# A change to a kernel

A Trainium2 kernel in raw Bass. Each change is traced through the code before it is run; then its result is given, and at the end why.

## The inputs

The reference program's inputs, by name, type and shape:

~~~text
x: float32 [8, 64, 64, 96]
L0_conv_in_proj_w: float32 [384, 96]
L0_conv_conv_w: float32 [192, 1, 3, 3]
L0_conv_conv_b: float32 [192]
L0_conv_x_proj_w: float32 [4, 38, 192]
L0_conv_dt_proj_w: float32 [4, 192, 6]
L0_conv_dt_proj_b: float32 [4, 192]
L0_conv_A_logs: float32 [768, 16]
L0_conv_Ds: float32 [768]
L0_conv_ln_g: float32 [192]
L0_conv_ln_b: float32 [192]
L0_conv_out_proj_w: float32 [96, 192]
L1_conv_W1: float32 [384, 96]
L1_conv_b1: float32 [384]
L1_conv_W2: float32 [96, 384]
L1_conv_b2: float32 [96]
L1_conv_coef: float32 [384, 3]
~~~

## The kernel

This version passes the check below. Parts that the changes do not touch are left out, as marked.

~~~python
from contextlib import ExitStack
import numpy as np
import concourse.bass as bass
from concourse import mybir
ALU = mybir.AluOpType
ACT = mybir.ActivationFunctionType
AX = mybir.AxisListType
F32 = mybir.dt.float32
F32R = mybir.dt.float32r
NB = 8
HW = 64
L = HW * HW
C = 96
ND = 192
NS = 16
NK = 4
NR = 6
HID = 384
PADW = HW + 2
TC = 1024
NCH = L // TC
NG = 4
NJ = 3
class Queue:
    def __init__(self, sem):
        self.sem = sem
        self.n = 0
        self.items = []
        self.waited = {}
    def wait(self, *marks):
        for m in marks:
            if m is None:
                continue
            sem, count = m
            if self.waited.get(sem.num, 0) < count:
                self.waited[sem.num] = count
                self.items.append((0, sem, count))
    def op(self, fn, *marks):
        self.wait(*marks)
        self.n += 1
        self.items.append((1, fn, self.sem, 1))
        return (self.sem, self.n)
    def emit(self, eng):
        for it in self.items:
            if it[0] == 0:
                eng.wait_ge(it[1], it[2])
            elif it[0] == 2:
                eng.preload_act_table_set("natural_log_exp_and_others")
            else:
                it[1](eng).then_inc(it[2], it[3])
class DmaRing:
    def __init__(self, queue, sems):
        self.queue = queue
        self.sems = sems
        self.counts = [0] * len(sems)
        self.i = 0
    def dma(self, out, in_, *marks):
        k = self.i % len(self.sems)
        self.i += 1
        if self.counts[k]:
            self.queue.wait((self.sems[k], self.counts[k]))
        self.queue.wait(*marks)
        self.counts[k] += 16
        self.queue.items.append((1, lambda e: e.dma_start(out, in_), self.sems[k], 16))
        return (self.sems[k], self.counts[k])
    def drain(self):
        for s, c in zip(self.sems, self.counts):
            if c:
                self.queue.wait((s, c))
class Phase:
    def __init__(self, nc, ctx, name):
        def sem(x):
            return ctx.enter_context(nc.semaphore(f"{name}_{x}"))
        self.nc = nc
        self.pe, self.ve, self.ac, self.po, self.sp = (Queue(sem(x)) for x in ("pe", "ve", "ac", "po", "sp"))
        self.ld = DmaRing(self.sp, [sem(f"ld{i}") for i in range(6)])
        self.st = DmaRing(self.sp, [sem(f"st{i}") for i in range(6)])
    def run(self):
        self.ld.drain()
        self.st.drain()
        with self.nc.Block() as block:
            @block.sync
            def _(e):
                self.sp.emit(e)
            @block.tensor
            def _(e):
                self.pe.emit(e)
            @block.vector
            def _(e):
                self.ve.emit(e)
            @block.scalar
            def _(e):
                self.ac.emit(e)
            @block.gpsimd
            def _(e):
                self.po.emit(e)
def pre_phase(nc, P, T, S):
    win, cwr, cb, gmat, eps = (T(n, s) for n, s in (
        ("win", [C, 2 * ND]), ("cwr", [C, 9, ND]), ("cb", [C, 2]), ("gmat", [C, C]), ("eps", [C, 1])))
    wtap = T("wtap", [C, 9, ND])
    m_w = [P.ld.dma(win[:], S["winT"]), P.ld.dma(cwr[:], S["cwr"]), P.ld.dma(cb[:], S["cb"]),
           P.ld.dma(gmat[:], S["gmat"])]
    m_eps = P.ve.op(lambda e: e.memset(eps[:], 1e-5))
    m_tap = None
    for t in range(9):
        m_tap = P.ve.op(lambda e, t=t: e.tensor_tensor(wtap[:, t, :], win[:, 0:ND], cwr[:, t, :], ALU.mult), *m_w)
    xt = [T(f"xt{i}", [C, L]) for i in range(2)]
    xp = [T(f"xp{i}", [C, PADW, PADW]) for i in range(2)]
    xs = [T(f"xs{i}", [C, 2048]) for i in range(4)]
    st = T("st", [C, 8, 6])
    mv = T("mv", [C, 8])
    ps = S["psum"]
    m_pad = [P.po.op(lambda e, i=i: e.memset(xp[i][:], 0.0)) for i in range(2)]
    xt_free = [None, None]
    xp_free = [None, None]
    ps_free = [None] * 8
    xs_free = [None] * 4
    mv_free = None
    pi = xi = 0
    for b in range(NB):
        s = b % 2
        m_x = P.ld.dma(xt[s][:], S["xT"][b], xt_free[s])
        for i in range(8):
            m = P.ve.op(lambda e, i=i, s=s: e.bn_stats(st[:, i, :], xt[s][:, i * 512:(i + 1) * 512]), m_x)
        m = P.ve.op(lambda e: e.bn_aggr(mv[:, 0:2], st[:].rearrange("p a b -> p (a b)")), m, mv_free)
        m = P.ve.op(lambda e: e.scalar_tensor_tensor(mv[:, 1:2], mv[:, 0:1], mv[:, 0:1], mv[:, 1:2], ALU.mult, ALU.add), m)
        g = pi % 8
        pi += 1
        m = P.pe.op(lambda e, g=g: e.matmul(ps[g][0:C, 0:2], gmat[:], mv[:, 0:2], start=True, stop=True),
                    m, m_w[3], ps_free[g])
        m = ps_free[g] = P.ve.op(lambda e, g=g: e.tensor_copy(mv[:, 2:4], ps[g][0:C, 0:2]), m)
        m = P.ve.op(lambda e: e.scalar_tensor_tensor(mv[:, 4:5], mv[:, 2:3], mv[:, 2:3], mv[:, 3:4], ALU.mult, ALU.subtract), m)
        m = P.ac.op(lambda e: e.activation(mv[:, 5:6], mv[:, 4:5], ACT.Ln, bias=eps[:], scale=-1.0), m, m_eps)
        m = P.ac.op(lambda e: e.activation(mv[:, 6:7], mv[:, 5:6], ACT.Exp, scale=-0.5), m)
        m = P.ve.op(lambda e: e.scalar_tensor_tensor(mv[:, 7:8], mv[:, 2:3], -1.0, mv[:, 6:7], ALU.mult, ALU.mult), m)
        m_n = P.ac.op(lambda e, s=s: e.activation(
            xp[s][:, 1:HW + 1, 1:HW + 1], xt[s][:].rearrange("p (h w) -> p h w", w=HW),
            ACT.Identity, bias=mv[:, 7:8], scale=mv[:, 6:7]), m, m_pad[s], xp_free[s])
        xt_free[s] = m_n
        mv_free = m_n
        for q in range(2):
            for kind in range(2):
                for half in range(2):
                    x = xi % 4
                    xi += 1
                    for r in range(4):
                        h0 = (q * 4 + r) * 8
                        g = pi % 8
                        pi += 1
                        def mm(e, g=g, s=s, h0=h0, half=half, kind=kind):
                            if kind == 1:
                                return e.matmul(ps[g][0:C, :], win[:, ND + half * C:ND + (half + 1) * C],
                                                xp[s][:, h0 + 1:h0 + 9, 1:HW + 1], start=True, stop=True)
                            for t in range(9):
                                i = e.matmul(ps[g][0:C, :], wtap[:, t, half * C:(half + 1) * C],
                                             xp[s][:, h0 + t // 3:h0 + t // 3 + 8, t % 3:t % 3 + HW],
                                             start=(t == 0), stop=(t == 8))
                            return i
                        m = P.pe.op(mm, m_n, m_tap, ps_free[g])
                        if r == 0:
                            P.ac.wait(xs_free[x])
                        bias = cb[:, half:half + 1] if kind == 0 else 0.0
                        m = ps_free[g] = P.ac.op(lambda e, g=g, x=x, r=r, bias=bias: e.activation(
                            xs[x][:, r * 512:(r + 1) * 512], ps[g][0:C, :], ACT.Silu, bias=bias), m, *m_w)
                        last_pe = (P.pe.sem, P.pe.n)
                    dst = S["xa"] if kind == 0 else S["sz"]
                    xs_free[x] = P.st.dma(dst[b, half, :, q * 2048:(q + 1) * 2048], xs[x][:], m)
        xp_free[s] = last_pe
    P.run()
def scan_phase(nc, P, T, S):
    wx = T("wx", [C, NK, 2, C])
    dtw = T("dtw", [38, NK * ND])
    dtb = T("dtb", [C, NK * 2])
    ndtb = T("ndtb", [C, NK * 2])
    ds = T("ds", [C, 2, NK])
    dsum = T("dsum", [C, 2])
    c20 = T("c20", [C, 1])
    am = T("am", [128, NK * 2 * NJ * NG])
    selbf = T("selbf", [C, 8, 128])
    selb = T("selb", [C, 8, 128], F32R)
    seld = T("seld", [C, NJ, 128])
    sely = T("sely", [128, 32])
    m_c = [P.ld.dma(wx[:], S["wx"]), P.ld.dma(dtw[32:38, :], S["dtw"]), P.ld.dma(dtb[:], S["dtb"]),
           P.ld.dma(ds[:], S["ds"]), P.ld.dma(am[:], S["alog"]), P.ld.dma(selbf[:], S["selb"]),
           P.ld.dma(seld[:], S["seld"]), P.ld.dma(sely[:], S["sely"])]
    P.ac.items.append((2,))
    m = P.ac.op(lambda e: e.activation(am[:], am[:], ACT.Exp), *m_c)
    m_am = P.ac.op(lambda e: e.mul(am[:], am[:], -1.0), m)
    m_sel = P.ve.op(lambda e: e.tensor_copy(selb[:], selbf[:]), *m_c)
    m_c20 = P.ve.op(lambda e: e.memset(c20[:], 20.0))
    m_nb = P.ve.op(lambda e: e.tensor_scalar(ndtb[:], dtb[:], -1.0, 20.0, ALU.mult, ALU.add))
    m_ds = P.ve.op(lambda e: e.tensor_reduce(dsum[:], ds[:], AX.X, ALU.add))
    u = T("u", [C, 2, L])
    ya = T("ya", [C, 2, L])
    rep = T("rep", [128, NG, 2, TC])
    NRING = 4
    dlr = T("dlr", [128, NRING, TC])
    dur = T("dur", [128, NRING, TC])
    NE, NH, NC_ = 3, 3, 4
    E = T("E", [128, NE, TC])
    H = T("H", [128, NH, TC])
    HC = T("HC", [128, NC_, TC])
    dl = T("dl", [C, TC])
    dlu = T("dlu", [C, TC])
    sx = T("sx", [C, TC], F32R)
    dts = T("dts", [38, TC])
    car = T("car", [128, 2 * NJ * NG])
    psum = S["psumall"]
    stage = [psum[:, 0:1024], psum[:, 1024:2048]]
    dbu = psum[:, 2048:3072]
    yps = psum[:, 3072:4096]
    free = {}
    stage_n = [0]
    def view(t, k, half, t0):
        if k % 2 == 0:
            return t[:, half, t0:t0 + TC]
        return t[:, half, :].rearrange("p (h w) -> p w h", w=HW)[:, t0 // HW:(t0 + TC) // HW, :]
    def viewn(t, k, half, t0, n):
        if k % 2 == 0:
            return t[:, half, t0:t0 + n]
        return t[:, half, :].rearrange("p (h w) -> p w h", w=HW)[:, t0 // HW:(t0 + n) // HW, :]
    def shaped(ap, k):
        return ap if k % 2 == 0 else ap.rearrange("p (w h) -> p w h", h=HW)
    def next_stage():
        i = stage_n[0] % 2
        stage_n[0] += 1
        return i, free.get(("stage", i))
    steps = [(b, k, ci, half) for b in range(NB) for k in range(NK) for ci in range(NCH) for half in range(2)]
    m_u = {}
    m_yinit = {}
    ring_n = [0]
    rep_ready = {}
    rep_used = {}
    slots = {}
    last_u_read = [None]
    u_reads = []
    def t_of(k, ci):
        return TC * (ci if k < 2 else NCH - 1 - ci)
    def load_u(b):
        m_u[b] = [P.ld.dma(u[:, h, :], S["xa"][b, h], *u_reads) for h in range(2)]
    def prep(n):
        b, k, ci, half = steps[n]
        t0 = t_of(k, ci)
        st = {}
        def xproj():
            i, fr = next_stage()
            def mm(e):
                for sub in range(2):
                    for h in range(2):
                        r = e.matmul(stage[i][0:C, sub * 512:(sub + 1) * 512], wx[:, k, h, :],
                                     viewn(u, k, h, t0 + sub * 512, 512), start=(h == 0), stop=(h == 1))
                return r
            m = P.pe.op(mm, fr, *m_u[b], *m_c)
            u_reads.append(m)
            md = P.ac.op(lambda e: e.copy(dts[32:38, :], stage[i][32:38, :]), m, free.get("dts"))
            ms = P.ac.op(lambda e: e.copy(sx[:], stage[i][0:C, :]), m, free.get("sx"))
            mv = P.ve.op(lambda e: e.tensor_tensor(sx[64:96, :], stage[i][64:96, :], sx[64:96, :], ALU.subtract), ms, md)
            free[("stage", i)] = mv
            st_sx[0] = mv
            st_dts[0] = md
        def reps(g):
            def f():
                for c in range(2):
                    i, fr = next_stage()
                    def mm(e, i=i, c=c):
                        for sub in range(2):
                            r = e.matmul(stage[i][:, sub * 512:(sub + 1) * 512], selb[:, 2 * g + c, :],
                                         sx[:, sub * 512:(sub + 1) * 512], start=True, stop=True)
                        return r
                    m = P.pe.op(mm, fr, st_sx[0], m_sel)
                    free["sx"] = m
                    mr = P.ac.op(lambda e, i=i, c=c: e.copy(rep[:, g, c, :], stage[i][:]), m,
                                 rep_used.get((g, c)))
                    free[("stage", i)] = mr
                    rep_ready[(g, c)] = mr
            return f
        def dt():
            i, fr = next_stage()
            def mm(e):
                for sub in range(2):
                    r = e.matmul(stage[i][0:C, sub * 512:(sub + 1) * 512],
                                 dtw[32:38, k * ND + half * C:k * ND + (half + 1) * C],
                                 dts[32:38, sub * 512:(sub + 1) * 512], start=True, stop=True)
                return r
            m = P.pe.op(mm, fr, st_dts[0], *m_c)
            free["dts"] = m
            kk = k * 2 + half
            m1 = P.ac.op(lambda e: e.activation(dlu[:], stage[i][0:C, :], ACT.Relu, bias=ndtb[:, kk:kk + 1], scale=-1.0),
                         m, free.get("dlu"), m_nb)
            m1 = P.ac.op(lambda e: e.activation(dlu[:], dlu[:], ACT.Exp, bias=c20[:], scale=-1.0), m1, m_c20)
            m1 = P.ac.op(lambda e: e.activation(dlu[:], dlu[:], ACT.Ln, bias=1.0), m1)
            st["ln"] = m1
            st["i"] = i
        def dlm():
            i = st["i"]
            kk = k * 2 + half
            m = P.ve.op(lambda e: e.scalar_tensor_tensor(dl[:], stage[i][0:C, :], dtb[:, kk:kk + 1], dlu[:], ALU.add, ALU.max),
                        st["ln"], free.get("dl"))
            free[("stage", i)] = m
            st["dl"] = m
        def dlum():
            m = P.po.op(lambda e: e.tensor_tensor(shaped(dlu[:], k), shaped(dl[:], k), view(u, k, half, t0), ALU.mult),
                        st["dl"], *m_u[b])
            u_reads.append(m)
            st["dlu"] = m
        def bc(j):
            def f():
                r = ring_n[0] % NRING
                ring_n[0] += 1
                slots[(n, j)] = r
                for (src, dst, key, mk) in ((dl, dlr, "dl", st["dl"]), (dlu, dur, "dlu", st["dlu"])):
                    i, fr = next_stage()
                    def mm(e, i=i, src=src):
                        for sub in range(2):
                            x = e.matmul(stage[i][:, sub * 512:(sub + 1) * 512], seld[:, j, :],
                                         src[:, sub * 512:(sub + 1) * 512], start=True, stop=True)
                        return x
                    m = P.pe.op(mm, fr, mk)
                    free[key] = m
                    ma = P.ac.op(lambda e, i=i, dst=dst: e.copy(dst[:, r, :], stage[i][:]), m,
                                 free.get((key, "ring", r)))
                    free[("stage", i)] = ma
                    slots[(n, j, key)] = ma
            return f
        parts = [[] for _ in range(12)]
        if half == 0:
            parts[0].append(xproj)
        parts[1].append(dt)
        parts[3].append(dlm)
        parts[4].append(dlum)
        parts[7].append(bc(0))
        parts[9].append(bc(1))
        parts[10].append(bc(2))
        if half == 0:
            parts[3].append(reps(0))
            parts[6].append(reps(1))
            parts[8].append(reps(2))
            parts[11].append(reps(3))
        return parts
    st_sx = [None]
    st_dts = [None]
    def unit(n, g, j, un):
        b, k, ci, half = steps[n]
        r = slots[(n, j)]
        ae = ((k * 2 + half) * NJ + j) * NG + g
        cc = (half * NJ + j) * NG + g
        e_, h_, c_ = un % NE, un % NH, un % NC_
        m_e = P.ac.op(lambda e: e.activation(E[:, e_, :], dlr[:, r, :], ACT.Exp, scale=am[:, ae:ae + 1]),
                      slots[(n, j, "dl")], free.get(("E", e_)), m_am)
        if g == NG - 1:
            free[("dl", "ring", r)] = m_e
        m = P.ve.op(lambda e: e.tensor_tensor(dbu, dur[:, r, :], rep[:, g, 0, :], ALU.mult),
                    slots[(n, j, "dlu")], rep_ready[(g, 0)], free.get("dbu"))
        if g == NG - 1:
            free[("dlu", "ring", r)] = m
        rep_used[(g, 0)] = m
        init = 0.0 if ci == 0 else car[:, cc:cc + 1]
        if k < 2:
            def scan(e):
                return e.tensor_tensor_scan(H[:, h_, :], E[:, e_, :], dbu, init, ALU.mult, ALU.add)
            last = TC - 1
        else:
            def scan(e):
                return e.tensor_tensor_scan(H[:, h_, ::-1], E[:, e_, ::-1], dbu[:, ::-1], init, ALU.mult, ALU.add)
            last = 0
        m_h = P.ve.op(scan, m, m_e, free.get(("H", h_)), free.get(("Hcar", h_)), free.get(("car", cc)))
        free["dbu"] = m_h
        free[("E", e_)] = m_h
        free[("HH", h_)] = m_h
        m_p = P.po.op(lambda e: e.tensor_tensor(HC[:, c_, :], H[:, h_, :], rep[:, g, 1, :], ALU.mult),
                      m_h, rep_ready[(g, 1)], free.get(("HC", c_)))
        rep_used[(g, 1)] = m_p
        free[("H", h_)] = m_p
        if ci < NCH - 1:
            carries.append((h_, cc, last, m_h))
        group.append((c_, j, m_p))
        if j == NJ - 1:
            items = list(group)
            group.clear()
            def mm(e, items=items):
                for sub in range(2):
                    for (c, jj, _) in items:
                        x = e.matmul(yps[32 * jj:32 * jj + 32, sub * 512:(sub + 1) * 512], sely[:],
                                     HC[:, c, sub * 512:(sub + 1) * 512], start=(g == 0), stop=(g == NG - 1))
                return x
            m = P.pe.op(mm, m_p, free.get("yps") if g == 0 else None)
            for (c, _, _) in items:
                free[("HC", c)] = m
            free["ydone"] = m
    group = []
    carries = []
    def carry():
        while carries:
            h_, cc, last, m_h = carries.pop(0)
            m = P.ac.op(lambda e, h_=h_, cc=cc, last=last: e.copy(car[:, cc:cc + 1], H[:, h_, last:last + 1]), m_h)
            free[("car", cc)] = m
            free[("Hcar", h_)] = m
    def yadd(n, done):
        b, k, ci, half = steps[n]
        t0 = t_of(k, ci)
        m = P.ve.op(lambda e: e.tensor_tensor(view(ya, k, half, t0), view(ya, k, half, t0), shaped(yps[0:C, :], k), ALU.add),
                    done, *m_yinit[b])
        free["yps"] = m
        return m
    load_u(0)
    for part in prep(0):
        for f in part:
            f()
    un = 0
    m_out = []
    pend = None
    for n, (b, k, ci, half) in enumerate(steps):
        nxt = prep(n + 1) if n + 1 < len(steps) and steps[n + 1][0] == b else None
        first = (k, ci, half) == (0, 0, 0)
        for x in range(12):
            g, j = divmod(x, NJ)
            unit(n, g, j, un)
            un += 1
            if x == 1 and pend is not None:
                pend()
                pend = None
            if first and x == 2:
                m_yinit[b] = [P.ac.op(lambda e, h=h: e.activation(ya[:, h, :], u[:, h, :], ACT.Copy, scale=dsum[:, h:h + 1]),
                                      *m_u[b], *m_out, m_ds) for h in range(2)]
                u_reads.extend(m_yinit[b])
            if nxt:
                for f in nxt[x]:
                    f()
            if len(carries) > 1 or (carries and x == 11):
                keep = [] if x == 11 else [carries.pop()]
                carry()
                carries.extend(keep)
        last_of_b = (k, ci, half) == (NK - 1, NCH - 1, 1)
        if last_of_b:
            m = yadd(n, free["ydone"])
            m_out = [P.st.dma(S["ya"][b, h], ya[:, h, :], m) for h in range(2)]
            if b + 1 < NB:
                load_u(b + 1)
                u_reads.clear()
                for part in prep(n + 1):
                    for f in part:
                        f()
        else:
            pend = lambda n=n, done=free["ydone"]: yadd(n, done)
    P.run()
def post_phase(nc, P, T, S):
    jm = T("jm", [C, C])
    lng = T("lng", [C, 2])
    lnb = T("lnb", [C, 2])
    eps = T("eps2", [C, 1])
    wo = T("wo", [C, 2, C])
    w1t = T("w1t", [C, HID])
    w1n = T("w1n", [128, 3, C])
# ... lines 454 to 463 left out
    mt = T("mt", [C, C])
    m_c = [P.ld.dma(a[:], S[n]) for a, n in ((jm, "jmat"), (lng, "lng"), (lnb, "lnb"), (wo, "woT"), (w1t, "w1T"),
                                             (w1n, "w1n"), (b1, "b1"), (w2t, "w2T"), (co, "coef"), (b2, "b2"),
                                             (ut, "upT"), (dn, "dnT"), (g2, "gmat2"))]
    m_k = [P.ve.op(lambda e: e.memset(eps[:], 1e-5)), P.ve.op(lambda e: e.memset(one[:], 1.0))]
    for m3 in range(3):
        m_k.append(P.ve.op(lambda e, m3=m3: e.tensor_scalar(w2s[:, m3, :], w2t[:, m3, :], co[:, m3, 2:3], None, ALU.mult), *m_c))
        m_k.append(P.ve.op(lambda e, m3=m3: e.tensor_scalar(w2c[:, m3, :], w2t[:, m3, :], co[:, m3, 1:2], None, ALU.mult)))
    ps = S["psum"]
    ps_free = [None] * 8
    pi = [0]
    def bank():
        g = pi[0] % 8
        pi[0] += 1
        return g, ps_free[g]
    g, fr = bank()
    def mm(e, g=g):
        for m3 in range(3):
            x = e.matmul(ps[g][0:C, 0:C], w1n[:, m3, :], w2c[:, m3, :], start=(m3 == 0), stop=(m3 == 2))
        return x
    m = P.pe.op(mm, *m_k, *m_c)
    m_mt = ps_free[g] = P.ve.op(lambda e, g=g: e.tensor_copy(mt[:], ps[g][0:C, 0:C]), m)
    y = T("y", [C, 2, L])
# ... lines 487 to 501 left out
    free = {}
    flip = [0]
    def evac(fn_a, fn_v, *marks):
        flip[0] += 1
        if flip[0] % 2:
            return P.ac.op(fn_a, *marks)
        return P.ve.op(fn_v, *marks)
    def copy2(dst, src, *marks):
        return evac(lambda e: e.copy(dst, src), lambda e: e.tensor_copy(dst, src), *marks)
    for b in range(NB):
        m_y = [P.ld.dma(y[:, h, :], S["ya"][b, h], free.get("y")) for h in range(2)]
        m_x1 = P.ld.dma(x1[:].rearrange("p w c -> p (w c)"), S["xh"][b], free.get("x1"))
        m_yd = None
        for q in range(8):
            s = q % 2
            sl = slice(q * 512, (q + 1) * 512)
            m_z = [P.ld.dma(sz[:, s, h, :], S["sz"][b, h, :, sl], free.get(("sz", s))) for h in range(2)]
            g, fr = bank()
            def mm(e, g=g, sl=sl):
                for h in range(2):
                    x = e.matmul(ps[g][0:C, :], jm[:], y[:, h, sl], start=(h == 0), stop=(h == 1))
                return x
            m = P.pe.op(mm, fr, *m_y, *m_c)
            for h in range(2):
                m = P.ve.op(lambda e, g=g, h=h, sl=sl: e.tensor_tensor(y[:, h, sl], y[:, h, sl], ps[g][0:C, :], ALU.subtract), m)
            ps_free[g] = m
            m = P.ac.op(lambda e, s=s, sl=sl: e.activation(sq[:, s, :, :], y[:, :, sl], ACT.Square), m, free.get(("sq", s)))
            g, fr = bank()
            def mm2(e, g=g, s=s):
                for h in range(2):
                    x = e.matmul(ps[g][0:C, :], jm[:], sq[:, s, h, :], start=(h == 0), stop=(h == 1))
                return x
            m = free[("sq", s)] = P.pe.op(mm2, fr, m)
            m = P.ac.op(lambda e, g=g, s=s: e.activation(rs[:, s, :], ps[g][0:C, :], ACT.Ln, bias=eps[:]), m, *m_k,
                        free.get(("rs", s)))
            ps_free[g] = m
            m = P.ac.op(lambda e, s=s: e.activation(rs[:, s, :], rs[:, s, :], ACT.Exp, scale=-0.5), m)
            for h in range(2):
                mh = P.ve.op(lambda e, h=h, s=s, sl=sl: e.tensor_tensor(y[:, h, sl], y[:, h, sl], rs[:, s, :], ALU.mult), m)
            free[("rs", s)] = mh
            for h in range(2):
                m = P.ac.op(lambda e, h=h, sl=sl: e.activation(y[:, h, sl], y[:, h, sl], ACT.Identity,
                                                               bias=lnb[:, h:h + 1], scale=lng[:, h:h + 1]), mh)
            for h in range(2):
                m_yd = P.po.op(lambda e, h=h, s=s, sl=sl: e.tensor_tensor(y[:, h, sl], y[:, h, sl], sz[:, s, h, :], ALU.mult),
                               m, *m_z)
            free[("sz", s)] = m_yd
        yv = y[:].rearrange("p a (h w) -> p a w h", w=HW)
        for w0 in range(0, HW, 4):
            g, fr = bank()
            def mm(e, g=g, w0=w0):
                for w in range(4):
                    for h in range(2):
                        x = e.matmul(ps[g][0:64, w * C:(w + 1) * C], yv[:, h, w0 + w, :], wo[:, h, :],
                                     start=(h == 0), stop=(h == 1))
                return x
            m = P.pe.op(mm, fr, m_yd)
            free["y"] = m
            m = ps_free[g] = P.ve.op(lambda e, g=g, w0=w0: e.tensor_tensor(
                x1[:, w0:w0 + 4, :], x1[:, w0:w0 + 4, :],
                ps[g][0:64, 0:4 * C].rearrange("p (w c) -> p w c", c=C), ALU.add), m, m_x1)
        m_x = m
        xsq = t1[0:64, 0:HW * C].rearrange("p (w c) -> p w c", c=C)
        ma = P.ac.op(lambda e: e.activation(xsq, x1[:], ACT.Square), m_x, free.get("t1"))
        m1 = P.ve.op(lambda e: e.tensor_reduce(s12[:, 0, :], x1[:].rearrange("p w c -> p c w"), AX.X, ALU.add), m_x,
                     free.get("s12"))
        m2 = P.ve.op(lambda e: e.tensor_reduce(s12[:, 1, :], xsq.rearrange("p w c -> p c w"), AX.X, ALU.add), ma)
        m_t1 = m2
        g, fr = bank()
        def mm(e, g=g):
            for i in range(2):
                x = e.matmul(ps[g][0:C, i:i + 1], s12[:, i, :], one[:, 0:1], start=True, stop=True)
            return x
        m = free["s12"] = P.pe.op(mm, fr, m1, m2)
        m = ps_free[g] = P.ve.op(lambda e, g=g: e.tensor_copy(cm[:, 0:2], ps[g][0:C, 0:2]), m, free.get("cm"))
        g, fr = bank()
        m = P.pe.op(lambda e, g=g: e.matmul(ps[g][0:C, 0:2], g2[:], cm[:, 0:2], start=True, stop=True), fr, m)
# ... lines 579 to 585 left out
        g, fr = bank()
        def mm(e, g=g):
            for i in range(3):
                x = e.matmul(ps[g][:, i:i + 1], w1t[:, i * 128:(i + 1) * 128], cm[:, 7:8], start=True, stop=True)
            return x
# ... lines 591 to 594 left out
        g, fr = bank()
        def mm(e, g=g):
            for i in range(3):
                x = e.matmul(ps[g][0:1, 0:C], vv[:, i:i + 1], w2t[:, i, :], start=(i == 0), stop=(i == 2))
            return x
# ... lines 600 to 603 left out
            def mm(e, g=g, c0=c0):
                for i in range(4):
                    x = e.matmul(ps[g][0:64, i * 128:(i + 1) * 128], x1[:, :, c0 + i], ut[:], start=True, stop=True)
                return x
# ... lines 608 to 616 left out
            def mm(e, g=g, h0=h0):
                for i in range(4):
                    x = e.matmul(ps[g][0:C, i * 128:(i + 1) * 128], t1v[:, :, h0 + i], ut[:], start=True, stop=True)
                return x
# ... lines 621 to 634 left out
            def mm(e, g=g, q=q, hh=hh):
                for i in range(4):
                    for m3 in range(3):
                        e.matmul(ps[g][:, i * C:(i + 1) * C], hs[:, hh, m3, i * 128:(i + 1) * 128], w2s[:, m3, :],
                                 start=(m3 == 0), stop=False)
                    x = e.matmul(ps[g][:, i * C:(i + 1) * C], xu[:, q % 3, i * 128:(i + 1) * 128], mts[:],
                                 start=False, stop=True)
                return x
# ... lines 643 to 649 left out
            def mm(e, g=g, c0=c0):
                for i in range(8):
                    x = e.matmul(ps[g][:, i * 64:(i + 1) * 64], t2[:, :, c0 + i], dn[:], start=True, stop=True)
                return x
# ... lines 654 to 658 left out
            def mm(e, g=g, c0=c0):
                e.matmul(ps[g][0:64, :], dn[:], t3[:, c0 * 64:(c0 + 8) * 64], start=True, stop=False)
                return e.matmul(ps[g][0:64, :], one[0:1, :], cr[0:1, c0:c0 + 8].unsqueeze(2).to_broadcast([1, 8, 64]),
                                start=False, stop=True)
# ... lines 663 to 669 left out
CONSTS = ["gmat", "gmat2", "jmat", "selb", "seld", "sely", "upT", "dnT"]
def build_program(nc, S):
    with ExitStack() as top:
        psum = top.enter_context(nc.psum_tensor("psum", [128, 4096], F32))
        S["psumall"] = psum
        S["psum"] = [psum[:, i * 512:(i + 1) * 512] for i in range(8)]
        for name, shape in (("xa", [NB, 2, C, L]), ("sz", [NB, 2, C, L]), ("ya", [NB, 2, C, L])):
            S[name] = nc.dram_tensor(f"scr_{name}", shape, F32, kind="Internal").ap()
        for name, phase in (("pre", pre_phase), ("scan", scan_phase), ("post", post_phase)):
            with ExitStack() as ctx:
                def T(n, shape, dt=F32):
                    return ctx.enter_context(nc.sbuf_tensor(n, shape, dt))
                phase(nc, Phase(nc, ctx, name), T, S)
# ... lines 683 to 687 left out
    selb = np.zeros((C, 8, 128), f)
# ... lines 689 to 693 left out
    seld = np.zeros((C, 3, 128), f)
# ... lines 695 to 698 left out
    def mask(edge):
        r = np.ones(128)
        r[33:96] = 0
        r[32] = r[96] = edge
        return r
    def operator(edge):
        return np.real(np.fft.ifft(np.fft.fft(np.eye(128), axis=0) * mask(edge)[:, None], axis=0))
# ... lines 706 to 741 left out
def kernel(**inputs):
# ... lines 743 to 747 left out
    arrays, S = {}, {}
    for name, a in data.items():
        arrays[f"in_{name}"] = a
        S[name] = nc.dram_tensor(f"in_{name}", a.shape, mybir.dt.from_np(a.dtype), kind="ExternalInput").ap()
    S["out"] = nc.dram_tensor("out_0_dram", (NB, HW, HW * C), F32, kind="ExternalOutput").ap()
# ... lines 753 to 756 left out
~~~

## The check

Each version is built for the chip and then run in the instruction-level simulator with its race detector on. The run must end, and the outputs must be finite and agree with the reference within bounds. A version can fail by a data race, a semaphore race, a deadlock, NaN or inf, wrong values, a read of memory that it has not written, or a refusal by the build. The simulator fills memory that was never written with NaN and refuses most reads of bytes that still belong to an earlier tile. The race detector takes semaphore waits and drains, with what follows from them, as order. Queue order serves between TensorE's matmuls and transposes, except in the row-tile case below; on another engine it does not order a compute instruction's write after an earlier compute instruction's read, whatever the distance. It also counts as data races, when nothing orders them, two engines on one PSUM bank and 32-partition quadrant, reads included; two matmuls from different row tiles of one tiling mode into one bank and quadrant; and two Pool instructions in which different Q7 cores both read or both write the same 16 partitions, the cores being counted from each operand's start partition. A wait on an engine's compute instruction covers its earlier compute instructions. Most reads of SBUF or PSUM bytes last written under another tensor's name are refused, padding included.

## Change 1, to the kernel above

~~~diff
--- before.py
+++ after.py
@@ -21,6 +21,16 @@
 NCH = L // TC
 NG = 4
 NJ = 3
+YLAG = 3
+FILL = ["x_pe", "x_ac", "x_ve", "dt_pe", "dt_ac", "dt_ve", "dt_po", "rep0_pe", "rep0_ac", "bc0_pe", "bc0_ac",
+        "bc1_pe", "bc1_ac", "bc2_pe", "bc2_ac", "rep1_pe", "rep1_ac"]
+PLAN_NEW_CHUNK = [(0, "x_pe"), (1, "x_ac"), (2, "x_ve dt_pe"), (3, "dt_ac"), (4, "dt_ve dt_po"), (6, "rep0_pe"),
+                  (7, "rep0_ac bc0_pe"), (8, "bc0_ac"), (9, "rep1_pe"), (10, "rep1_ac bc1_pe"),
+                  (11, "bc1_ac bc2_pe"), (12, "bc2_ac rep2_pe"), (13, "rep2_ac"), (15, "rep3_pe"), (16, "rep3_ac")]
+PLAN_SAME_CHUNK = [(4, "dt_pe"), (5, "dt_ac"), (6, "dt_ve dt_po"), (8, "bc0_pe"), (9, "bc0_ac"),
+                   (10, "bc1_pe"), (11, "bc1_ac bc2_pe"), (12, "bc2_ac")]
+PLAN_NEXT_IMAGE = [(7, "x_pe"), (8, "x_ac"), (9, "x_ve dt_pe"), (10, "dt_ac"), (11, "dt_ve dt_po rep0_pe rep0_ac bc0_pe bc0_ac bc1_pe bc1_ac bc2_pe"),
+                   (12, "bc2_ac rep1_pe"), (13, "rep1_ac rep2_pe"), (14, "rep2_ac"), (15, "rep3_pe"), (16, "rep3_ac")]
 class Queue:
     def __init__(self, sem):
         self.sem = sem
@@ -176,27 +186,27 @@
     dsum = T("dsum", [C, 2])
     c20 = T("c20", [C, 1])
     am = T("am", [128, NK * 2 * NJ * NG])
-    selbf = T("selbf", [C, 8, 128])
     selb = T("selb", [C, 8, 128], F32R)
     seld = T("seld", [C, NJ, 128])
     sely = T("sely", [128, 32])
+    rep = T("rep", [128, NG, 2, TC])
+    selbf = rep[0:C, 0, 0, :].rearrange("p (a b) -> p a b", b=128)
     m_c = [P.ld.dma(wx[:], S["wx"]), P.ld.dma(dtw[32:38, :], S["dtw"]), P.ld.dma(dtb[:], S["dtb"]),
-           P.ld.dma(ds[:], S["ds"]), P.ld.dma(am[:], S["alog"]), P.ld.dma(selbf[:], S["selb"]),
+           P.ld.dma(ds[:], S["ds"]), P.ld.dma(am[:], S["alog"]), P.ld.dma(selbf, S["selb"]),
            P.ld.dma(seld[:], S["seld"]), P.ld.dma(sely[:], S["sely"])]
     P.ac.items.append((2,))
     m = P.ac.op(lambda e: e.activation(am[:], am[:], ACT.Exp), *m_c)
     m_am = P.ac.op(lambda e: e.mul(am[:], am[:], -1.0), m)
-    m_sel = P.ve.op(lambda e: e.tensor_copy(selb[:], selbf[:]), *m_c)
+    m_sel = P.ve.op(lambda e: e.tensor_copy(selb[:], selbf), *m_c)
     m_c20 = P.ve.op(lambda e: e.memset(c20[:], 20.0))
     m_nb = P.ve.op(lambda e: e.tensor_scalar(ndtb[:], dtb[:], -1.0, 20.0, ALU.mult, ALU.add))
     m_ds = P.ve.op(lambda e: e.tensor_reduce(dsum[:], ds[:], AX.X, ALU.add))
     u = T("u", [C, 2, L])
     ya = T("ya", [C, 2, L])
-    rep = T("rep", [128, NG, 2, TC])
     NRING = 4
     dlr = T("dlr", [128, NRING, TC])
     dur = T("dur", [128, NRING, TC])
-    NE, NH, NC_ = 3, 3, 4
+    NE, NH, NC_ = 3, 3, 6
     E = T("E", [128, NE, TC])
     H = T("H", [128, NH, TC])
     HC = T("HC", [128, NC_, TC])
@@ -230,9 +240,8 @@
     m_yinit = {}
     ring_n = [0]
     rep_ready = {}
-    rep_used = {}
+    rep_used = {(0, 0): m_sel}
     slots = {}
-    last_u_read = [None]
     u_reads = []
     def t_of(k, ci):
         return TC * (ci if k < 2 else NCH - 1 - ci)
@@ -242,7 +251,8 @@
         b, k, ci, half = steps[n]
         t0 = t_of(k, ci)
         st = {}
-        def xproj():
+        kk = k * 2 + half
+        def x_pe():
             i, fr = next_stage()
             def mm(e):
                 for sub in range(2):
@@ -250,31 +260,34 @@
                         r = e.matmul(stage[i][0:C, sub * 512:(sub + 1) * 512], wx[:, k, h, :],
                                      viewn(u, k, h, t0 + sub * 512, 512), start=(h == 0), stop=(h == 1))
                 return r
-            m = P.pe.op(mm, fr, *m_u[b], *m_c)
-            u_reads.append(m)
-            md = P.ac.op(lambda e: e.copy(dts[32:38, :], stage[i][32:38, :]), m, free.get("dts"))
-            ms = P.ac.op(lambda e: e.copy(sx[:], stage[i][0:C, :]), m, free.get("sx"))
-            mv = P.ve.op(lambda e: e.tensor_tensor(sx[64:96, :], stage[i][64:96, :], sx[64:96, :], ALU.subtract), ms, md)
-            free[("stage", i)] = mv
-            st_sx[0] = mv
-            st_dts[0] = md
-        def reps(g):
-            def f():
-                for c in range(2):
-                    i, fr = next_stage()
-                    def mm(e, i=i, c=c):
-                        for sub in range(2):
-                            r = e.matmul(stage[i][:, sub * 512:(sub + 1) * 512], selb[:, 2 * g + c, :],
-                                         sx[:, sub * 512:(sub + 1) * 512], start=True, stop=True)
-                        return r
-                    m = P.pe.op(mm, fr, st_sx[0], m_sel)
-                    free["sx"] = m
-                    mr = P.ac.op(lambda e, i=i, c=c: e.copy(rep[:, g, c, :], stage[i][:]), m,
-                                 rep_used.get((g, c)))
-                    free[("stage", i)] = mr
-                    rep_ready[(g, c)] = mr
-            return f
-        def dt():
+            st["x"] = i, P.pe.op(mm, fr, *m_u[b], *m_c)
+            u_reads.append(st["x"][1])
+        def x_ac():
+            i, m = st["x"]
+            st_x["dts"] = P.ac.op(lambda e: e.copy(dts[32:38, :], stage[i][32:38, :]), m, free.get("dts"))
+            st["sx"] = P.ac.op(lambda e: e.copy(sx[:], stage[i][0:C, :]), m, free.get("sx"))
+        def x_ve():
+            i, _ = st["x"]
+            m = P.ve.op(lambda e: e.tensor_tensor(sx[64:96, :], stage[i][64:96, :], sx[64:96, :], ALU.subtract),
+                        st["sx"], st_x["dts"])
+            free[("stage", i)] = st_x["sx"] = m
+        def rep_pe(g):
+            for c in range(2):
+                i, fr = next_stage()
+                def mm(e, i=i, c=c):
+                    for sub in range(2):
+                        r = e.matmul(stage[i][:, sub * 512:(sub + 1) * 512], selb[:, 2 * g + c, :],
+                                     sx[:, sub * 512:(sub + 1) * 512], start=True, stop=True)
+                    return r
+                m = P.pe.op(mm, fr, st_x["sx"], m_sel)
+                free["sx"] = m
+                st[("rep", g, c)] = i, m
+        def rep_ac(g):
+            for c in range(2):
+                i, m = st[("rep", g, c)]
+                mr = P.ac.op(lambda e, i=i, c=c: e.copy(rep[:, g, c, :], stage[i][:]), m, rep_used.get((g, c)))
+                free[("stage", i)] = rep_ready[(g, c)] = mr
+        def dt_pe():
             i, fr = next_stage()
             def mm(e):
                 for sub in range(2):
@@ -282,63 +295,50 @@
                                  dtw[32:38, k * ND + half * C:k * ND + (half + 1) * C],
                                  dts[32:38, sub * 512:(sub + 1) * 512], start=True, stop=True)
                 return r
-            m = P.pe.op(mm, fr, st_dts[0], *m_c)
-            free["dts"] = m
-            kk = k * 2 + half
-            m1 = P.ac.op(lambda e: e.activation(dlu[:], stage[i][0:C, :], ACT.Relu, bias=ndtb[:, kk:kk + 1], scale=-1.0),
-                         m, free.get("dlu"), m_nb)
-            m1 = P.ac.op(lambda e: e.activation(dlu[:], dlu[:], ACT.Exp, bias=c20[:], scale=-1.0), m1, m_c20)
-            m1 = P.ac.op(lambda e: e.activation(dlu[:], dlu[:], ACT.Ln, bias=1.0), m1)
-            st["ln"] = m1
-            st["i"] = i
-        def dlm():
-            i = st["i"]
-            kk = k * 2 + half
-            m = P.ve.op(lambda e: e.scalar_tensor_tensor(dl[:], stage[i][0:C, :], dtb[:, kk:kk + 1], dlu[:], ALU.add, ALU.max),
-                        st["ln"], free.get("dl"))
-            free[("stage", i)] = m
-            st["dl"] = m
-        def dlum():
-            m = P.po.op(lambda e: e.tensor_tensor(shaped(dlu[:], k), shaped(dl[:], k), view(u, k, half, t0), ALU.mult),
-                        st["dl"], *m_u[b])
-            u_reads.append(m)
-            st["dlu"] = m
-        def bc(j):
-            def f():
-                r = ring_n[0] % NRING
-                ring_n[0] += 1
-                slots[(n, j)] = r
-                for (src, dst, key, mk) in ((dl, dlr, "dl", st["dl"]), (dlu, dur, "dlu", st["dlu"])):
-                    i, fr = next_stage()
-                    def mm(e, i=i, src=src):
-                        for sub in range(2):
-                            x = e.matmul(stage[i][:, sub * 512:(sub + 1) * 512], seld[:, j, :],
-                                         src[:, sub * 512:(sub + 1) * 512], start=True, stop=True)
-                        return x
-                    m = P.pe.op(mm, fr, mk)
-                    free[key] = m
-                    ma = P.ac.op(lambda e, i=i, dst=dst: e.copy(dst[:, r, :], stage[i][:]), m,
-                                 free.get((key, "ring", r)))
-                    free[("stage", i)] = ma
-                    slots[(n, j, key)] = ma
-            return f
-        parts = [[] for _ in range(12)]
-        if half == 0:
-            parts[0].append(xproj)
-        parts[1].append(dt)
-        parts[3].append(dlm)
-        parts[4].append(dlum)
-        parts[7].append(bc(0))
-        parts[9].append(bc(1))
-        parts[10].append(bc(2))
-        if half == 0:
-            parts[3].append(reps(0))
-            parts[6].append(reps(1))
-            parts[8].append(reps(2))
-            parts[11].append(reps(3))
-        return parts
-    st_sx = [None]
-    st_dts = [None]
+            free["dts"] = m = P.pe.op(mm, fr, st_x["dts"], *m_c)
+            st["dt"] = i, m
+        def dt_ac():
+            i, m = st["dt"]
+            m = P.ac.op(lambda e: e.activation(dlu[:], stage[i][0:C, :], ACT.Relu, bias=ndtb[:, kk:kk + 1], scale=-1.0),
+                        m, free.get("dlu"), m_nb)
+            m = P.ac.op(lambda e: e.activation(dlu[:], dlu[:], ACT.Exp, bias=c20[:], scale=-1.0), m, m_c20)
+            st["ln"] = P.ac.op(lambda e: e.activation(dlu[:], dlu[:], ACT.Ln, bias=1.0), m)
+        def dt_ve():
+            i, _ = st["dt"]
+            m = P.ve.op(lambda e: e.scalar_tensor_tensor(dl[:], stage[i][0:C, :], dtb[:, kk:kk + 1], dlu[:],
+                                                         ALU.add, ALU.max), st["ln"], free.get("dl"))
+            free[("stage", i)] = st["dl"] = m
+        def dt_po():
+            st["dlu"] = P.po.op(lambda e: e.tensor_tensor(shaped(dlu[:], k), shaped(dl[:], k), view(u, k, half, t0),
+                                                          ALU.mult), st["dl"], *m_u[b])
+            u_reads.append(st["dlu"])
+        def bc_pe(j):
+            for (src, key) in ((dl, "dl"), (dlu, "dlu")):
+                i, fr = next_stage()
+                def mm(e, i=i, src=src):
+                    for sub in range(2):
+                        x = e.matmul(stage[i][:, sub * 512:(sub + 1) * 512], seld[:, j, :],
+                                     src[:, sub * 512:(sub + 1) * 512], start=True, stop=True)
+                    return x
+                free[key] = m = P.pe.op(mm, fr, st[key])
+                st[("bc", j, key)] = i, m
+        def bc_ac(j):
+            r = ring_n[0] % NRING
+            ring_n[0] += 1
+            slots[(n, j)] = r
+            for (dst, key) in ((dlr, "dl"), (dur, "dlu")):
+                i, m = st[("bc", j, key)]
+                ma = P.ac.op(lambda e, i=i, dst=dst: e.copy(dst[:, r, :], stage[i][:]), m, free.get((key, "ring", r)))
+                free[("stage", i)] = slots[(n, j, key)] = ma
+        fs = {"x_pe": x_pe, "x_ac": x_ac, "x_ve": x_ve, "dt_pe": dt_pe, "dt_ac": dt_ac, "dt_ve": dt_ve, "dt_po": dt_po}
+        for j in range(NJ):
+            fs[f"bc{j}_pe"] = lambda j=j: bc_pe(j)
+            fs[f"bc{j}_ac"] = lambda j=j: bc_ac(j)
+        for g in range(NG):
+            fs[f"rep{g}_pe"] = lambda g=g: rep_pe(g)
+            fs[f"rep{g}_ac"] = lambda g=g: rep_ac(g)
+        return fs
+    st_x = {}
     def unit(n, g, j, un):
         b, k, ci, half = steps[n]
         r = slots[(n, j)]
@@ -366,82 +366,81 @@
         m_h = P.ve.op(scan, m, m_e, free.get(("H", h_)), free.get(("Hcar", h_)), free.get(("car", cc)))
         free["dbu"] = m_h
         free[("E", e_)] = m_h
-        free[("HH", h_)] = m_h
         m_p = P.po.op(lambda e: e.tensor_tensor(HC[:, c_, :], H[:, h_, :], rep[:, g, 1, :], ALU.mult),
                       m_h, rep_ready[(g, 1)], free.get(("HC", c_)))
         rep_used[(g, 1)] = m_p
         free[("H", h_)] = m_p
+        def carry():
+            free[("car", cc)] = free[("Hcar", h_)] = P.ac.op(
+                lambda e: e.copy(car[:, cc:cc + 1], H[:, h_, last:last + 1]), m_h)
         if ci < NCH - 1:
-            carries.append((h_, cc, last, m_h))
+            at(un + 2, carry)
         group.append((c_, j, m_p))
         if j == NJ - 1:
             items = list(group)
             group.clear()
-            def mm(e, items=items):
+            def mm(e):
                 for sub in range(2):
                     for (c, jj, _) in items:
                         x = e.matmul(yps[32 * jj:32 * jj + 32, sub * 512:(sub + 1) * 512], sely[:],
                                      HC[:, c, sub * 512:(sub + 1) * 512], start=(g == 0), stop=(g == NG - 1))
                 return x
-            m = P.pe.op(mm, m_p, free.get("yps") if g == 0 else None)
-            for (c, _, _) in items:
-                free[("HC", c)] = m
-            free["ydone"] = m
+            def ysum():
+                m = P.pe.op(mm, m_p, free.get("yps") if g == 0 else None)
+                for (c, _, _) in items:
+                    free[("HC", c)] = m
+                free["ydone"] = m
+            at(un + YLAG, ysum)
     group = []
-    carries = []
-    def carry():
-        while carries:
-            h_, cc, last, m_h = carries.pop(0)
-            m = P.ac.op(lambda e, h_=h_, cc=cc, last=last: e.copy(car[:, cc:cc + 1], H[:, h_, last:last + 1]), m_h)
-            free[("car", cc)] = m
-            free[("Hcar", h_)] = m
-    def yadd(n, done):
+    events = {}
+    def at(when, fn):
+        events.setdefault(when, []).append(fn)
+    def yadd(n):
         b, k, ci, half = steps[n]
         t0 = t_of(k, ci)
-        m = P.ve.op(lambda e: e.tensor_tensor(view(ya, k, half, t0), view(ya, k, half, t0), shaped(yps[0:C, :], k), ALU.add),
-                    done, *m_yinit[b])
-        free["yps"] = m
-        return m
+        free["yps"] = P.ve.op(lambda e: e.tensor_tensor(view(ya, k, half, t0), view(ya, k, half, t0),
+                                                        shaped(yps[0:C, :], k), ALU.add), free["ydone"], *m_yinit[b])
+        if (k, ci, half) == (NK - 1, NCH - 1, 1):
+            m_out[b] = [P.st.dma(S["ya"][b, h], ya[:, h, :], free["yps"]) for h in range(2)]
+    def yinit(b, h, q):
+        sl = slice(q * 1024, (q + 1) * 1024)
+        m = P.ac.op(lambda e: e.activation(ya[:, h, sl], u[:, h, sl], ACT.Copy, scale=dsum[:, h:h + 1]),
+                    *m_u[b], *m_out.get(b - 1, ()), m_ds)
+        m_yinit.setdefault(b, []).append(m)
+        u_reads.append(m)
+    m_out = {}
     load_u(0)
-    for part in prep(0):
-        for f in part:
+    fs = prep(0)
+    for name in FILL:
+        fs[name]()
+    for g in (2, 3):
+        at(3 * g - 5, fs[f"rep{g}_pe"])
+        at(3 * g - 4, fs[f"rep{g}_ac"])
+    un = 0
+    for n, (b, k, ci, half) in enumerate(steps):
+        if (k, ci, half) == (0, 0, 0):
+            for i in range(8):
+                at(un + 11 + i // 2, lambda b=b, i=i: yinit(b, i % 2, i // 2))
+        at(un + 12 + 4, lambda n=n: yadd(n))
+        if n + 1 < len(steps):
+            nb, _, _, nh = steps[n + 1]
+            fs = prep(n + 1)
+            if nb != b:
+                u_done = list(u_reads)
+                u_reads.clear()
+                m_u[nb] = [P.ld.dma(u[:, h, :], S["xa"][nb, h], *u_done) for h in range(2)]
+            plan = PLAN_NEXT_IMAGE if nb != b else PLAN_NEW_CHUNK if nh == 0 else PLAN_SAME_CHUNK
+            for x, names in plan:
+                for name in names.split():
+                    at(un + x, fs[name])
+        for x in range(12):
+            unit(n, x // NJ, x % NJ, un)
+            for f in events.pop(un, ()):
+                f()
+            un += 1
+    while events:
+        for f in events.pop(min(events)):
             f()
-    un = 0
-    m_out = []
-    pend = None
-    for n, (b, k, ci, half) in enumerate(steps):
-        nxt = prep(n + 1) if n + 1 < len(steps) and steps[n + 1][0] == b else None
-        first = (k, ci, half) == (0, 0, 0)
-        for x in range(12):
-            g, j = divmod(x, NJ)
-            unit(n, g, j, un)
-            un += 1
-            if x == 1 and pend is not None:
-                pend()
-                pend = None
-            if first and x == 2:
-                m_yinit[b] = [P.ac.op(lambda e, h=h: e.activation(ya[:, h, :], u[:, h, :], ACT.Copy, scale=dsum[:, h:h + 1]),
-                                      *m_u[b], *m_out, m_ds) for h in range(2)]
-                u_reads.extend(m_yinit[b])
-            if nxt:
-                for f in nxt[x]:
-                    f()
-            if len(carries) > 1 or (carries and x == 11):
-                keep = [] if x == 11 else [carries.pop()]
-                carry()
-                carries.extend(keep)
-        last_of_b = (k, ci, half) == (NK - 1, NCH - 1, 1)
-        if last_of_b:
-            m = yadd(n, free["ydone"])
-            m_out = [P.st.dma(S["ya"][b, h], ya[:, h, :], m) for h in range(2)]
-            if b + 1 < NB:
-                load_u(b + 1)
-                u_reads.clear()
-                for part in prep(n + 1):
-                    for f in part:
-                        f()
-        else:
-            pend = lambda n=n, done=free["ydone"]: yadd(n, done)
     P.run()
 def post_phase(nc, P, T, S):
     jm = T("jm", [C, C])
~~~

### Trace

1. The diff, hunk by hunk.
- Constants: `YLAG = 3`, the `FILL` list and three `PLAN_*` tables of unit offsets.
- `selbf` becomes a view of `rep[0:C, 0, 0, :]`. `rep` is created earlier, and `NC_` goes from 4 to 6.
- `rep_used` starts as `{(0, 0): m_sel}`.
- `prep` now returns named parts split by engine (`x_pe`/`x_ac`/`x_ve`, `rep_pe`/`rep_ac`, `dt_*`, `bc_*`). They touch the two PSUM stage slots (banks 0-1 and 2-3), `sx`, `dts`, `dl`, `dlu`, `rep` and the rings.
- `unit`: the carry copy is deferred to `un + 2` and the `yps` matmul to `un + YLAG`.
- The driver becomes an `events` table. `yadd` runs at `un + 16`, `yinit` is cut into eight pieces, and the next image's load is issued inside the last step.

2. Does SBUF still hold the tensors? In bytes per partition: wx 3072, dtw 3072, dtb, ndtb and ds 96, dsum 8, c20 4, am 384, selb 4096, seld 1536, sely 128, which makes 12396. Then rep, u and ya 98304; dlr and dur 32768; E and H 24576; HC 24576; dl, dlu, sx and dts 16384; car 96. The total is 209100. The Trainium skill's SBUF page gives about 208 KiB usable, leaving about 3,700. Rounding two dozen sizes up to 32 bytes does not use that. Keeping a separate `selbf` would have reached 213196, so the alias is what makes it fit.

3. Is the alias safe? The DMA writes `rep[0:C,0,0,:]` under the name `rep`, as 96 rows of 1024 viewed as 8 by 128. `m_sel` reads it after `*m_c`. The first other writer is `rep0_ac` in `FILL`, which waits on `rep_used.get((g, c))`, that is `m_sel` for (0, 0). Ordered.

4. The rotation of HC, H, car and yps. Group units 0-2 fill HC slots 0-2, and units 3-5 fill slots 3-5. Unit 6 reuses slot 0. `ysum` of units 0-2 is recorded at 2 + 3 = 5, after unit 5 and before unit 6, so `free.get(("HC", c_))` is current. The H slot of unit 0 returns at unit 3, and its carry is recorded after unit 2, so `Hcar` is current. A `car` column is read again 24 units later. In yps, the last `ysum` of a step runs at 11 + 3 = 14, `yadd` at 16, and the next step's first `ysum` at 12 + 5 = 17, which finds `free["yps"]` set. These close.

5. The rings. `NRING = 4`. On the first step, slots 0, 1 and 2 serve step 0. Step 1's `bc0_ac` at 9 takes slot 3, `bc1_ac` at 11 takes slot 0 (freed by unit 9), and `bc2_ac` at 12 takes slot 1 (freed by unit 10). Uses start at units 12, 13 and 14. Closed.

6. The stage slots are the sensitive place. `next_stage` returns `free.get(("stage", i))` as recorded at the time of the call, and slots alternate. Two outstanding allocations are the maximum: a third before the first one's evacuation has been recorded receives a stale mark. In `PLAN_NEW_CHUNK`: `x_pe` at 0, freed at 2; `dt_pe` at 2, freed at 4; `rep0_pe` (two slots) at 6, freed at 7 before `bc0_pe`; then 8; `rep1_pe` at 9, freed at 10 before `bc1_pe`; `bc1_ac bc2_pe` at 11; `bc2_ac rep2_pe` at 12; 13; `rep3_pe` at 15; `rep3_ac` at 16.

7. At the join with the following `PLAN_SAME_CHUNK`, offset 16 equals offset 4 of the next step. `rep3_ac` was inserted one step earlier and so precedes `dt_pe` in that list. The join of `bc2_ac` (12) with the next `x_pe` (0) is ordered the same way. `PLAN_NEXT_IMAGE` also ends with `rep3_ac` at 16. The steady trips close.

8. Does the first trip keep the same margin? `FILL` runs `rep0` and `rep1` completely. Then `at(3 * g - 5, ...)` and `at(3 * g - 4, ...)` give `rep2_pe` at 1, `rep2_ac` at 2, `rep3_pe` at 4, `rep3_ac` at 5. Step 0 is half 0, so step 1 has `nh == 1` in the same image, and `PLAN_SAME_CHUNK` inserts `dt_pe` at 0 + 4 = 4 and `dt_ac` at 5. At unit 4 the list therefore begins `rep3_pe`, `dt_pe`; `rep3_ac` comes only at 5. In the steady trips `rep3` sits one unit earlier (3 and 4).

9. Following unit 4 with slots. Allocations in `FILL`: `x` takes 0, `dt` takes 1, `rep0` 0 and 1, three `bc` pairs 0 and 1 each, `rep1` 0 and 1. `rep2` takes 0 and 1 at unit 1, freed by its ACT copies recorded at unit 2. At unit 4 `rep3` c = 0 takes slot 0 and c = 1 takes slot 1. Then `dt_pe` takes slot 0, and `free[("stage", 0)]` still names `rep2`'s copy. Its waits are `fr` (that old copy), `st_x["dts"]` and `*m_c`, all already met for the PE.

10. Could another wait put `rep3_ac` ahead of that `dt_pe`? `Queue.op` adds only its marks, and nothing stands in the PE list between `rep3_pe` and `dt_pe` in this event list. The ACT copy `e.copy(rep[:, g, c, :], stage[i][:])` for c = 0 waits on its own `rep3` matmul and on `rep_used`, not on `dt_pe`. Thus the `dt_pe` write to `stage[0][0:C]`, in banks 0-1, and the ACT read of the same bytes have no order either way. PE order separates only the two matmuls. The Trainium skill's PSUM page says a TensorE write and a ScalarE read of one bank and quadrant at once collide.

11. What follows: ACT issues the copy after unit 5's exponential, so it probably reads dt values in rows 0-95 and `rep[:, 3, 0, :]` would be wrong too. Nothing hangs, as the stale mark is already met. `dt_ac` follows `rep3_ac` on ACT and `dt_ve` later frees slot 0.

12. Remaining places, briefly. The next image's u load takes `list(u_reads)` at the last step's start, by which time that image's `dt_po`, `x_pe` and `yinit` are all recorded. `m_out[b - 1]` is set at offset 4 of the new image's first step, before `yinit` at 11. `sx` is rewritten only after `free["sx"]` names `rep3_pe`. All close.

13. Weighing: the sole fault is the start-up collision at unit 4, where the third stage allocation takes a stale free mark. It is present on every schedule, since no semaphore joins the two accesses. The forecast is a data race on PSUM stage 0 between the `dt_pe` matmul and the `rep3` copy; wrong values would come only behind it.

Verdict before the run: it fails with a data race (chance of passing: 4 in 100).

### Result

The version failed with a data race.

~~~text
PsumBankConflict: PSUM bank conflict (core 0): Activation READ(psum) and the earlier PE WRITE(psum) both use PSUM bank 0, partitions 0-31, and nothing orders them: the earlier instruction is PE instruction #1323 and engine Activation is only synchronized with PE instructions through #1320.
Prior Instruction I-3148 :  PE Matmult out=[dt.float32@psum_set:[[4096, 96], [1, 512]]] in=[dt.float32@dts_set+32768:[[1024, 6], [1, 512]], dt.float32@dtw_set+24672:[[768, 6], [1, 96]]] start_tensor_calc=True stop_tensor_calc=True tile_size=(32, 128) tile_position=(32, 0) 
Current Instruction I-39155 : ACT TensorCopy wait:S[scan_pe]>=15 out=[dt.float32@rep_set+6144:[[8192, 128], [1, 1024]]] in=[dt.float32@psum_set:[[4096, 128], [1, 1024]]]  update:S[scan_ac]++1
~~~

## Trying a fix

Steps 8 to 10 found this fault. The ACT read waits `scan_pe` >= 15, the count of `rep3` c = 0 when `FILL` and `rep2` are counted; offset 6144 is `rep[:, 3, 0, :]`. PE #1323 is the `dt_pe` matmul from `dts[32:38]`. Recording `rep3_ac` before it supplies the current mark.

~~~diff
--- before.py
+++ after.py
@@ -415,6 +415,6 @@
         fs[name]()
     for g in (2, 3):
-        at(3 * g - 5, fs[f"rep{g}_pe"])
-        at(3 * g - 4, fs[f"rep{g}_ac"])
+        at(3 * g - 6, fs[f"rep{g}_pe"])
+        at(3 * g - 5, fs[f"rep{g}_ac"])
     un = 0
     for n, (b, k, ci, half) in enumerate(steps):
~~~

The start now has `rep2` at units 0 and 1 and `rep3` at 3 and 4, like the steady trips. `rep3_ac` enters unit 4's list before the step loop adds `dt_pe`, which then waits for the copy of slot 0. `FILL` ends with `rep1_ac`, so `rep2_pe` at 0 finds current marks. No space changes. The joins recount as closed, the next image's too; the remaining risk is a fault elsewhere that the early stop hid. Chance of passing: 90 in 100.

The patched version passed the check.

The pass confirms that recording `rep3_ac` ahead of `dt_pe` is enough and that no second fault shows in the check; the patched version was not run on a chip. The patch cures the fault and gives up no part of the change: `dt_pe` gains only the wait it needs, for the copy. Recording `rep3_ac` at unit 4 right after `rep3_pe` would also do, without the unit between them; that was not run.

## Why change 1 failed

The deciding rule comes from the check's account of PSUM races and the Trainium skill's PSUM page: a PE write and an ACT read of one bank and quadrant need an order. The mark that `next_stage()` returns supplies it only if the slot's latest reader is already recorded at the call.

Before the change, `reps` recorded matmul and copy together, so each reuse found the current mark.

On a chip the fault would do harm: a collision, or `rep` likely filled with overwritten data.

The trace in hindsight. The forecast was right. Steps 8 and 9 decided it, and the patched version, which moves only these start-up offsets, passed.

Step 10 is false in "waits on its own `rep3` matmul and on `rep_used`": after unit 5 only g = 0 and 1 have entries, so `rep_used.get((3, 0))` is None. The conclusion stands.

The SBUF sum 209100, the HC, ring and `yps` offsets and the steady stage trips recount as written. The result settles the missing order, not the values: the wrong values in step 11 were not observed. The patched version settles, for the checker, the alias in step 3 and the space in step 2, both unchanged there. No step rested on left-out lines.

To carry over. When allocation and release of a rotating buffer become separately scheduled events, list the events of the start-up trip in insertion order and check that each reuse finds the latest reader already recorded; a correct steady trip does not cover a start-up with other offsets.
